# A change to a kernel

A Trainium2 kernel in raw Bass. Each change is traced through the code before it is run; then its result is given, and at the end why.

## The inputs

From the reference program:

~~~python
kernel_name = 'mk_prb_d1_jaxref_r4_de8ee5'
~~~

The reference program's inputs, by name, type and shape:

~~~text
L0_attn_X: float32 [8, 512, 256]
L0_attn_Wq: float32 [16, 256, 128]
L0_attn_bq: float32 [16, 128]
L0_attn_Wk: float32 [16, 256, 128]
L0_attn_bk: float32 [16, 128]
L0_attn_Wv: float32 [16, 256, 64]
L0_attn_bv: float32 [16, 64]
L0_attn_Wo: float32 [1024, 256]
L0_attn_bo: float32 [256]
L0_attn_gamma: float32 [256]
L0_attn_beta: float32 [256]
L0_attn_lam: float32 []
L0_ffn_switch_w: float32 [256, 8]
L0_ffn_switch_b: float32 [8]
L0_ffn_w1: float32 [8, 256, 1024]
L0_ffn_b1: float32 [8, 1024]
L0_ffn_w2: float32 [8, 1024, 256]
L0_ffn_b2: float32 [8, 256]
~~~

## The kernel

This version passes the check below. Parts that the changes do not touch are left out, as marked.

~~~python
from contextlib import ExitStack
import concourse.bass as bass
from concourse import mybir
F32 = mybir.dt.float32
F32R = mybir.dt.float32r
I32 = mybir.dt.int32
U32 = mybir.dt.uint32
ALU = mybir.AluOpType
ACT = mybir.ActivationFunctionType
AXX = mybir.AxisListType.X
P, LOG_P = 128, 7
B, S, E = 8, 512, 256
H, D = 16, 64
T = B * S
NT = T // P
KT = E // P
EPS = 1e-5
SCALE = float(D) ** -0.5
OUT_SCALE = 1.0 - 0.8
NE, F = 8, 1024
FT = F // P
FFN_TILE = 256
PAIR_TILES, HALF_TILES = T // FFN_TILE, NE - 1
FFN_TILES = PAIR_TILES + HALF_TILES
PAIR_SLOTS = PAIR_TILES * FFN_TILE
SLOTS = PAIR_SLOTS + HALF_TILES * P
FS = FFN_TILE // P
PAIRS = H // 2
QT = S // P
# ... lines 30 to 43 left out
MOMENT_STEPS, RECIPROCAL_STEP = 9, 5
def moments_first(nc, step, stats, mom):
    v = nc.vector
    mean, dif, ve, rec = (mom[:, k, :] for k in (0, 2, 3, 4))
    v.tensor_tensor(mean, stats[:, :, 1], stats[:, :, 4], ALU.add)
    v.tensor_tensor(dif, stats[:, :, 1], stats[:, :, 4], ALU.subtract)
    step(v.tensor_tensor(ve, stats[:, :, 2], stats[:, :, 5], ALU.add))
    v.tensor_scalar(mean, mean, 0.5, None, ALU.mult)
    v.tensor_scalar(dif, dif, 0.5, None, ALU.mult)
    step(v.tensor_scalar(ve, ve, 1.0 / E, EPS, ALU.mult, ALU.add))
    step(v.tensor_tensor(dif, dif, dif, ALU.mult))
    step(v.tensor_tensor(ve, ve, dif, ALU.add))
    step(v.reciprocal(rec, ve))
def moments_second(nc, dve, step, mom, s_root, roots):
    v = nc.vector
    rstd, dif, ve, root = (mom[:, k, :] for k in (1, 2, 3, 5))
    dve.wait_ge(s_root, roots)
    step(v.tensor_tensor(dif, root, root, ALU.mult))
    step(v.tensor_tensor(dif, dif, ve, ALU.mult))
    step(v.tensor_scalar(dif, dif, -0.5, 1.5, ALU.mult, ALU.add))
    step(v.tensor_tensor(rstd, root, dif, ALU.mult))
GROUP = 2 * P
GROUPS = T // GROUP
TURNS = ((0, 2), (2, 9), (9, 16))
# ... lines 68 to 75 left out
def front_stage(nc, ins, wp_d, xn_d, oW_d, oP_d, consts, slot_u, prob, tile_expert, token, ahead, s_ost):
    with ExitStack() as ctx:
        def sb(name, shape, dt=F32):
            return ctx.enter_context(nc.sbuf_tensor(name, shape, dt))
        def ps(name, shape):
            return ctx.enter_context(nc.psum_tensor(name, shape, F32))
        def sem(name):
            return ctx.enter_context(nc.semaphore(name))
# ... lines 84 to 121 left out
        moment_tiles, (ex,) = then([(f"stats{i}", [P, c, 6], F32) for i, c in enumerate(counts)]
                                + [(f"mom{i}", [P, 7, c], F32) for i, c in enumerate(counts)],
                                [("e", [P, EX, 2, S], F32)])
        stats, mom = moment_tiles[0:len(TURNS)], moment_tiles[len(TURNS):]
# ... lines 126 to 128 left out
        (xin,), pTs = then([("xin", [P, NT, E], F32)],
# ... lines 130 to 145 left out
        s_const, s_sw, s_bias = sem("n_const"), sem("n_sw"), sem("n_bias")
        s_x = [sem(f"n_x{n}") for n in range(GROUPS)]
        s_xst, s_stat, s_m, s_root, s_xn = sem("n_xst"), sem("n_stat"), sem("n_mom"), sem("n_root"), sem("n_xn")
        s_xnd = sem("n_xnd")
        s_xtr, s_xT, s_swhi, s_swlo = sem("n_xtr"), sem("n_xT"), sem("n_swhi"), sem("n_swlo")
        s_raw, s_rawv = [sem(f"w_raw{a}") for a in range(2)], [sem(f"w_rawv{a}") for a in range(2)]
        s_wvhi, s_wvlo = sem("w_vhi"), sem("w_vlo")
        s_wqs = sem("w_qs")
        s_wqhi, s_wqlo, s_wst = sem("w_qhi"), sem("w_qlo"), [sem(f"w_st{j}") for j in range(2)]
        s_ones, s_slots, s_hot, s_table, s_token, s_hot_dve = (sem(f"r_{x}") for x in ("ones", "slots", "hot", "table", "token", "hot_dve"))
        s_marks = sem("r_marks")
        s_lg, s_rd, s_re, s_rank, s_route = sem("r_lg"), sem("r_dve"), sem("r_exp"), sem("r_rank"), sem("r_route")
        s_w, s_wv = [sem(f"a_w{j}") for j in range(2)], [sem(f"a_wv{a}") for a in range(2)]
        s_dup = [[sem(f"a_dup{j}{u}") for u in range(2)] for j in range(2)]
        s_xhi, s_xlo = sem("a_xhi"), sem("a_xlo")
        s_proj, s_hi, s_lo, s_vp, s_v = sem("a_proj"), sem("a_hi"), sem("a_lo"), sem("a_vp"), sem("a_v")
        s_score, s_max, s_exp = sem("a_score"), sem("a_max"), sem("a_exp")
        s_rec, s_e2, s_comb = sem("a_rec"), sem("a_e2"), sem("a_comb")
        s_tr, s_pT, s_pv, s_ohi, s_o = sem("a_tr"), sem("a_pT"), sem("a_pv"), sem("a_ohi"), sem("a_o")
        s_lam, s_bq = sem("a_lam"), sem("a_bq")
# ... lines 166 to 190 left out
        def one_hot(engine, c, s_done):
            engine.tensor_scalar(low_hot_of(c), marks[:, 0:P], line[:, c:c + 1], None, ALU.is_equal)
            engine.tensor_scalar(high_hot[:, c, :], marks[:, M_HIGH:M_HIGH + SC], column[:, c:c + 1],
                                 consts[:, C_TOKEN + c:C_TOKEN + c + 1], ALU.is_equal, ALU.mult).then_inc(s_done, 1)
# ... lines 195 to 214 left out
        def normed(n):
            if n in ACT_GROUPS:
                return s_xn, 2 * ACT_GROUPS.index(n) + 2
            return s_xnd, 2 * DVE_GROUPS.index(n) + 2
# ... lines 219 to 223 left out
        def _(sp):
# ... lines 225 to 293 left out
            for n in range(9, GROUPS):
# ... lines 295 to 342 left out
        def _(pool):
            def split_x(quarter):
# ... lines 345 to 351 left out
                nc.gpsimd.tensor_tensor(xl[:, :, quarter * P:(quarter + 1) * P], x, hi.bitcast(F32), ALU.subtract
                                        ).then_inc(s_xlo, 1)
            def low_v(pair):
                pool.wait_ge(s_wvhi, pair + 1)
                nc.gpsimd.tensor_tensor(wv_of(pair, 1), wv_of(pair, 1, wv_raw), wv_of(pair, 0).bitcast(F32),
                                        ALU.subtract).then_inc(s_wvlo, 1)
            def store_xn(n):
                pool.wait_ge(*normed(n))
                pool.dma_start(xn_v[n], xin[:, 2 * n:2 * n + 2, :]).then_inc(s_xst, 16)
            def low_qk(pair, half):
                pool.wait_ge(s_wqhi, 2 * pair + half + 1)
                j, a, b = pair % 2, half * HALF, (half + 1) * HALF
                nc.gpsimd.tensor_tensor(w[j][:, 1, a:b], raw[j][:, a:b], w[j][:, 0, a:b].bitcast(F32),
                                        ALU.subtract).then_inc(s_wqlo, 1)
            for e in range(NE):
                last_op = nc.gpsimd.memset(weight[:, e:e + 1], float(NE - e))
            last_op.then_inc(s_ones, 1)
            low_qk(0, 0)
            pool.wait_ge(s_xhi, 1)
            nc.gpsimd.tensor_tensor(xl[:, :, 0:S], xT[:, :, 0:S], xh[0][:, :, :].bitcast(F32), ALU.subtract
# ... lines 372 to 375 left out
            nc.gpsimd.tensor_tensor(wv[0][:, 1, :, 2 * P:WVC], sw[:, :, :], wv[0][:, 0, :, 2 * P:WVC].bitcast(F32),
                                    ALU.subtract).then_inc(s_swlo, 1)
# ... lines 378 to 382 left out
            for n in range(7, GROUPS):
                store_xn(n)
            for g in range(STEPS):
# ... lines 386 to 391 left out
                nc.gpsimd.tensor_scalar(e2, e2, rrec[:, g % 4, 1:2], lam[:, 0:1], ALU.mult, ALU.mult).then_inc(s_e2, 1)
# ... lines 393 to 416 left out
            for s in range(FS):
                ahead.gather(pool, 1, s)
        @block.scalar
        def _(act):
# ... lines 421 to 435 left out
            def root(i):
                act.wait_ge(s_m, FIRST_SHIFT * i + RECIPROCAL_STEP)
                nc.scalar.activation(mom[i][:, 5, :], mom[i][:, 4, :], ACT.Sqrt).then_inc(s_root, 1)
            def normalise(n):
                i = turn_of(n)
                act.wait_ge(s_m, FIRST_SHIFT * (i + 1))
                for s in range(2):
                    c = 2 * (n - TURNS[i][0]) + s
                    tile = xin[:, 2 * n + s, :]
                    nc.scalar.activation(tile, tile, ACT.Identity, bias=mom[i][:, 6, c:c + 1],
                                         scale=mom[i][:, 1, c:c + 1]).then_inc(s_xn, 1)
# ... lines 447 to 460 left out
            def copy_pT(g):
                pair, st = g // TPP, g % TPP
                act.wait_ge(s_tr, g + 1)
                if g == 0:
                    act.wait_ge(s_xst, 16 * GROUPS)
# ... lines 466 to 477 left out
            root(0)
# ... lines 479 to 490 left out
            root(1)
# ... lines 492 to 503 left out
            root(2)
# ... lines 505 to 514 left out
            for n in range(11, GROUPS):
                evacuate(n)
            for g in range(STEPS):
# ... lines 518 to 525 left out
                for m in range(2):
# ... lines 527 to 533 left out
                    nc.scalar.activation(ex[:, g % EX, m, :], p_score[g % 2][:, m, :], ACT.Exp,
                                         bias=nmax[:, g % 2, m:m + 1],
                                         accum_out=rsum[:, g % 4, m:m + 1]).then_inc(s_exp, 1)
# ... lines 537 to 572 left out
        def _(dve):
            vec = nc.vector
            done = {i: 0 for i in range(len(TURNS))}
            def step_of(i):
                def step(ins_):
                    done[i] += 1
                    ins_.then_inc(s_m, 1)
                    dve.wait_ge(s_m, FIRST_SHIFT * i + done[i])
                return step
            def statistics(i):
                a, b = TURNS[i]
                for n in range(a, b):
                    dve.wait_ge(s_x[n], 16)
                    for s in range(2):
                        vec.bn_stats(stats[i][:, 2 * (n - a) + s, :], xin[:, 2 * n + s, :]).then_inc(s_stat, 1)
                dve.wait_ge(s_stat, 2 * b)
                moments_first(nc, step_of(i), stats[i], mom[i])
            def shift_and_scale(i):
                step = step_of(i)
                moments_second(nc, dve, step, mom[i], s_root, i + 1)
                step(vec.scalar_tensor_tensor(out=mom[i][:, 6, :], in0=mom[i][:, 0, :], scalar=-1.0,
                                              in1=mom[i][:, 1, :], op0=ALU.mult, op1=ALU.mult))
            def normalise(n):
                i = turn_of(n)
                for s in range(2):
                    c = 2 * (n - TURNS[i][0]) + s
                    tile = xin[:, 2 * n + s, :]
                    vec.tensor_scalar(tile, tile, mom[i][:, 0, c:c + 1], mom[i][:, 1, c:c + 1],
                                      ALU.subtract, ALU.mult).then_inc(s_xnd, 1)
            def routing():
                done = [0]
                def step(ins_):
                    done[0] += 1
                    ins_.then_inc(s_rd, 1)
                def ready():
                    dve.wait_ge(s_rd, done[0])
                dve.wait_ge(s_lg, NT)
                step(vec.tensor_reduce(col[:, :], lg[:, :, :], AXX, ALU.max))
                yield
                ready()
                step(vec.tensor_tensor(lg[:, :, :], lg[:, :, :], col[:, :].unsqueeze(2).to_broadcast(tne),
                                       ALU.subtract))
# ... lines 615 to 619 left out
                step(vec.tensor_reduce(den[:, :], exr[:, :, :], AXX, ALU.add))
                yield
                ready()
                step(vec.reciprocal(prob[:, :], den[:, :]))
                yield
                dve.wait_ge(s_ones, 2)
                step(vec.tensor_tensor(exr[:, :, :], oh[:, :, :], weight[:, :].unsqueeze(1).to_broadcast(tne),
                                       ALU.mult))
                yield
                ready()
                step(vec.tensor_reduce(col[:, :], exr[:, :, :], AXX, ALU.max))
                yield
                ready()
                step(vec.tensor_tensor(oh[:, :, :], exr[:, :, :], col[:, :].unsqueeze(2).to_broadcast(tne),
                                       ALU.is_equal))
                yield
                assert done[0] == ONEHOT
                dve.wait_ge(s_rank, 1)
                cnt = pC.rearrange("p t e -> p e t")
                for e in range(NE):
                    last_op = vec.tensor_tensor_scan(inc[:, e, :], ones[:, 0:NT], cnt[:, e, :], 0.0,
                                                     ALU.mult, ALU.add)
                step(last_op)
                yield
                ready()
                step(vec.tensor_tensor(exc[:, :, :], inc[:, :, :], cnt, ALU.subtract))
                yield
                ready()
                step(vec.tensor_tensor(lg[:, :, :], pR, exc[:, :, :].rearrange("p e t -> p t e"), ALU.add))
# ... lines 649 to 652 left out
                step(vec.tensor_tensor(units_of, count.to_broadcast(eu),
                                       marks[:, M_UNIT:M_PAIR].unsqueeze(1).to_broadcast(eu), ALU.is_gt))
                yield
                ready()
                step(vec.tensor_reduce(units[:, :], units_of, AXX, ALU.add))
                yield
                ready()
                step(vec.tensor_tensor(pairs_of, count.to_broadcast(ep),
# ... lines 661 to 663 left out
                step(vec.tensor_reduce(pairs[:, :], pairs_of, AXX, ALU.add))
                yield
                ready()
                step(vec.tensor_tensor_scan(pair_end[:, :], ones[:, 0:NE], pairs[:, :], 0.0, ALU.mult, ALU.add))
# ... lines 668 to 671 left out
                step(vec.tensor_tensor(pair_base[:, :], pair_end[:, :], pairs[:, :], ALU.subtract))
                yield
                ready()
                step(vec.scalar_tensor_tensor(out=less[:, :], in0=pair_base[:, :], scalar=float(PAIR_TILES),
                                              in1=pair_stop[:, :], op0=ALU.min, op1=ALU.subtract))
                yield
                ready()
                step(vec.scalar_tensor_tensor(out=singles[:, :], in0=less[:, :], scalar=float(FS), in1=units[:, :],
                                              op0=ALU.mult, op1=ALU.add))
# ... lines 681 to 685 left out
                step(vec.tensor_tensor_scan(single_end[:, :], ones[:, 0:NE], singles[:, :], 0.0, ALU.mult, ALU.add))
                yield
                step(vec.tensor_scalar(limit[:, :], less[:, :], -float(FFN_TILE), None, ALU.mult))
                yield
                ready()
                step(vec.tensor_tensor(single_at[:, :], single_end[:, :], singles[:, :], ALU.subtract))
                yield
                ready()
                step(vec.tensor_scalar(single_at[:, :], single_at[:, :], float(P), float(PAIR_SLOTS), ALU.mult, ALU.add))
                yield
                ready()
                step(vec.tensor_tensor(single_at[:, :], single_at[:, :], limit[:, :], ALU.subtract))
                yield
                ready()
                step(vec.scalar_tensor_tensor(out=shift[:, :], in0=pair_base[:, :], scalar=float(FFN_TILE),
                                              in1=single_at[:, :], op0=ALU.mult, op1=ALU.subtract))
                yield
                ready()
                step(vec.tensor_tensor(exr[:, :, :], lg[:, :, :], limit[:, :].unsqueeze(1).to_broadcast(tne), ALU.is_lt))
                yield
                ready()
                step(vec.tensor_tensor(exr[:, :, :], exr[:, :, :], shift[:, :].unsqueeze(1).to_broadcast(tne), ALU.mult))
                yield
                step(vec.tensor_tensor(lg[:, :, :], lg[:, :, :], single_at[:, :].unsqueeze(1).to_broadcast(tne), ALU.add))
                yield
                ready()
                step(vec.tensor_tensor(lg[:, :, :], lg[:, :, :], exr[:, :, :], ALU.add))
                yield
                ready()
                step(vec.tensor_tensor(lg[:, :, :], lg[:, :, :], oh[:, :, :], ALU.mult))
                yield
                ready()
                step(vec.tensor_reduce(col[:, :], lg[:, :, :], AXX, ALU.add))
# ... lines 719 to 729 left out
                vec.scalar_tensor_tensor(out=line[:, :], in0=column[:, :], scalar=-float(P), in1=col[:, :],
                                         op0=ALU.mult, op1=ALU.add).then_inc(s_slots, 1)
                yield
                for ends, a, b in ((pair_end, 0, PAIR_TILES), (single_end, PAIR_TILES, FFN_TILES)):
                    fe = [P, b - a, NE]
                    step(vec.tensor_tensor(past[:, a:b, :], ends[:, :].unsqueeze(1).to_broadcast(fe),
                                           consts[:, C_T + a:C_T + b].unsqueeze(2).to_broadcast(fe), ALU.is_le))
                    yield
                ready()
                step(vec.tensor_reduce(te_f[:, :], past, AXX, ALU.add))
# ... lines 740 to 746 left out
            def low_part(pair, what):
# ... lines 748 to 751 left out
                vec.scalar_tensor_tensor(out=parts[what[0]][u][:, 1, :], in0=bank_of(pair, what)[:, :], scalar=b,
                                         in1=parts[what[0]][u][:, 0, :].bitcast(F32),
                                         op0=ALU.add, op1=ALU.subtract).then_inc(s_lo, 1)
            def add_bv(n):
# ... lines 756 to 759 left out
                rows = bv[:, 2 * P * (it % QT):2 * P * (it % QT + 1)]
                banks = v_banks(n)
                if not with_logits(n):
                    vec.tensor_tensor(v[it % 2][:, 2 * half:2 * half + 2, :],
                                      banks[0][0].rearrange("p (t d) -> p t d", d=2 * P),
                                      rows.unsqueeze(1).to_broadcast([P, 2, 2 * P]), ALU.add).then_inc(s_v, 1)
                    return
                for s, (bank, o) in enumerate(banks):
                    t = n // PAIRS * QT + 2 * half + s
                    vec.tensor_tensor(lg[:, t, :], bank[:, 2 * P:WVC], swb[:, :], ALU.add).then_inc(s_lg, 1)
                    last_op = vec.tensor_tensor(v[it % 2][:, 2 * half + s, :], bank[:, 0:2 * P], rows, ALU.add)
                last_op.then_inc(s_v, 1)
            def reciprocals(g):
                dve.wait_ge(s_exp, 2 * g + 2)
                vec.reciprocal(rrec[:, g % 4, :], rsum[:, g % 4, :]).then_inc(s_rec, 1)
            def combine(g):
# ... lines 776 to 779 left out
                vec.scalar_tensor_tensor(out=pm[:, g % 4, :], in0=ex[:, g % EX, 0, :], scalar=rrec[:, g % 4, 0:1],
                                         in1=ex[:, g % EX, 1, :], op0=ALU.mult, op1=ALU.add).then_inc(s_comb, 1)
            def low_o(pair):
                dve.wait_ge(s_ohi, parted(pair))
                vec.tensor_tensor(oT[:, 1, :], p_pv[:, :], oT[:, 0, :].bitcast(F32), ALU.subtract
                                  ).then_inc(s_o, 1)
# ... lines 786 to 792 left out
            vec.tensor_scalar(bias[:, :, 0:2], bias[:, :, 0:2], SCALE, None, ALU.mult).then_inc(s_bq, 1)
            vec.tensor_scalar(lam[:, :], lam[:, :], -1.0, None, ALU.mult).then_inc(s_lam, 1)
# ... lines 795 to 800 left out
            for n in range(9, GROUPS):
# ... lines 802 to 805 left out
            for g in range(STEPS):
# ... lines 807 to 810 left out
                vec.tensor_reduce(nmax[:, g % 2, :], p_score[g % 2][:, :, :], AXX, ALU.max,
# ... lines 812 to 821 left out
                if st == 2 and pair >= 2 and not whole(pair - 2):
                    low_o(pair - 2)
# ... lines 824 to 835 left out
            assert next(route_on, "over") == "over"
# ... lines 837 to 840 left out
            def w1_low(n):
                for k in range(KT):
                    dve.wait_ge(ahead.s_w1hi, KT * n + k + 1)
                    w1p = ahead.tiles["w1p"][n]
                    vec.tensor_tensor(w1p[:, 1, k, :], ahead.tiles["w1"][n][:, k, :], w1p[:, 0, k, :].bitcast(F32),
                                      ALU.subtract).then_inc(ahead.s_w1lo, 1)
            w1_low(0)
            low_o(NPAIRS - 2)
            dve.wait_ge(ahead.s_xhi, 1)
            vec.tensor_tensor(ahead.xsp[0][:, 1, :, :], ahead.p_x[0][:, :, :], ahead.xsp[0][:, 0, :, :].bitcast(F32),
                              ALU.subtract).then_inc(ahead.s_xlo, 1)
            w1_low(1)
        @block.tensor
        def _(pe):
            def transpose_x(n):
                pe.wait_ge(*normed(n))
                if n >= 4:
                    pe.wait_ge(s_xT, n - 3)
                for k in range(KT):
                    for s in range(2):
                        last_op = nc.tensor.transpose(pX[n % 4][:, k, s * P:(s + 1) * P],
                                                      xin[:, 2 * n + s, k * P:(k + 1) * P], ident)
                last_op.then_inc(s_xtr, 1)
# ... lines 864 to 869 left out
            def project(pair, what):
# ... lines 871 to 894 left out
                for k in range(KT):
                    for c, (a, b) in enumerate(((0, 0), (0, 1), (1, 0))):
                        last_op = nc.tensor.matmul(bank[:, :], weights(j, a, what[0], u, k), x_part(batch, b, k, 0, S),
                                                   start=(k == 0 and c == 0), stop=(k == KT - 1 and c == 2))
                last_op.then_inc(s_proj, 1)
            def values(n):
# ... lines 901 to 913 left out
                for s, (bank, o) in enumerate(v_banks(n)):
                    c = (2 * half + s) * P
                    for k in range(KT):
                        for i, (a, b) in enumerate(((0, 0), (0, 1), (1, 0))):
                            last_op = nc.tensor.matmul(bank[:, o:o + columns], x_part(batch, a, k, c, c + P),
                                                       wv[it % 2][:, b, k, 0:columns],
                                                       start=(k == 0 and i == 0), stop=(k == KT - 1 and i == 2))
                last_op.then_inc(s_vp, 1)
            def scores(g):
# ... lines 923 to 928 left out
                for m in range(2):
                    for part in range(2):
                        last_op = nc.tensor.matmul(p_score[g % 2][:, m, :],
                                                   qs[j][u][:, m, qt * P:(qt + 1) * P], ks[j][u][:, m, part, :],
                                                   start=(part == 0), stop=(part == 1))
                last_op.then_inc(s_score, 1)
            def transposes(g):
# ... lines 936 to 940 left out
                for k in range(QT):
                    last_op = nc.tensor.transpose(p_tr[:, k, :], pm[:, g % 4, k * P:(k + 1) * P], ident)
                last_op.then_inc(s_tr, 1)
            def times_v(pair, key_tiles):
# ... lines 945 to 952 left out
                for k in key_tiles:
                    for u in range(2):
                        c = j * P + u * D
                        last_op = nc.tensor.matmul(p_pv[u * D:(u + 1) * D, :], v[it % 2][:, k, c:c + D],
                                                   pT[j][u][:, k, :], start=(k == 0), stop=(k == QT - 1))
                if key_tiles[-1] == QT - 1:
                    last_op.then_inc(ahead.s_last_pv if pair == NPAIRS - 1 else s_pv, 1)
            def find_tokens(quarter):
# ... lines 961 to 965 left out
                for c in range(NT // 4 * quarter, NT // 4 * (quarter + 1)):
                    last_op = nc.tensor.matmul(p_token, low_hot_of(c), high_hot[:, c, :],
                                               start=(c == 0), stop=(c == NT - 1))
                if quarter == 3:
                    last_op.then_inc(s_table, 1)
            def first_transposes():
                pe.wait_ge(s_token, 1)
                pe.wait_ge(ahead.landed["xs"][0], 16 * FS)
                for k in range(KT):
                    for s in range(FS):
                        last_op = nc.tensor.transpose(ahead.p_x[0][:, k, s * P:(s + 1) * P],
                                                      ahead.tiles["xs"][0][s][:, k * P:(k + 1) * P], ident)
                last_op.then_inc(ahead.s_tr, 1)
# ... lines 979 to 989 left out
            for n in range(11, GROUPS):
                transpose_x(n)
            pe.wait_ge(s_xT, GROUPS)
# ... lines 993 to 1019 left out
class Ahead:
    def __init__(self, nc, ins, xn_d, tile_expert, token, oT, warm, sem):
        sems = {k: [sem(f"f_{k}{j}") for j in range(2)] for k in ("xs", "w1", "w2", "b1", "b2")}
        self.oT, self.warm = oT, warm
        self.s_tr, self.s_xhi, self.s_xlo = sem("f_tr"), sem("f_xhi"), sem("f_xlo")
        self.s_w1hi, self.s_w1lo = sem("f_w1hi"), sem("f_w1lo")
        self.s_last_pv, self.s_last_hi, self.s_last_lo = sem("a_last_pv"), sem("a_last_hi"), sem("a_last_lo")
        self.nc, self.ins, self.xn_d, self.tile_expert, self.token, self.landed = nc, ins, xn_d, tile_expert, token, sems
        self.rest = [P, FS * 2 * E + 2 * FT + 2 * E]
        self.p_last = None
        with ExitStack() as early:
            def two(name, shape, dt=F32):
                return [early.enter_context(nc.sbuf_tensor(f"{name}_{j}", shape, dt)) for j in range(2)]
            self.tiles = {"w1p": two("w1p", [P, 2, KT, F], F32R), "w1": two("w1", [P, KT, F]),
                          "w2": two("w2", [P, FT, E])}
            self.tiles["xs"] = [two(f"xs{j}", [P, E]) for j in range(FS)]
            self.tiles["b1"], self.tiles["b2"] = two("b1", [P, FT]), two("b2", [P, E])
            two("w2p_place", [P, 2, FT, E])
            self.xsp = two("xsp", [P, 2, KT, FFN_TILE], F32R)
        with ExitStack() as early:
            for bank in range(6):
                early.enter_context(nc.psum_tensor(f"bank{bank}", [P, S], F32))
            self.p_x = [early.enter_context(nc.psum_tensor(f"p_x{j}", [P, KT, FFN_TILE], F32)) for j in range(2)]
# ... lines 1043 to 1050 left out
    def gather(self, pool, n, s):
        c = n * FS + s if n < PAIR_TILES else PAIR_TILES * (FS - 1) + n
        pool.indirect_dma_start(
            out=self.tiles["xs"][n % 2][s][:, :], out_offset=None, in_=self.xn_d,
            in_offset=bass.IndirectOffsetOnAxis(ap=self.token[:, c:c + 1], axis=0)
        ).then_inc(self.landed["xs"][n % 2], 16)
def ffn_and_output_stage(nc, ins, ys_d, oW_d, oP_d, consts, tile_expert, slot_u, prob, ahead, s_oT, out):
    with ExitStack() as ctx:
        def sb(name, shape, dt=F32):
            return ctx.enter_context(nc.sbuf_tensor(name, shape, dt))
        def ps(name, shape):
            return ctx.enter_context(nc.psum_tensor(name, shape, F32))
        def sem(name):
# ... lines 1064 to 1069 stand in the diff
            with ExitStack() as early:
                was = [early.enter_context(nc.sbuf_tensor(*x)) for x in first]
            return was, [ctx.enter_context(nc.sbuf_tensor(*x)) for x in second]
        w1p, w1, w2, b1, b2, xs = (ahead.tiles[k] for k in ("w1p", "w1", "w2", "b1", "b2", "xs"))
        sb("w1p_home", [P, 2, KT, F])
        op0 = sb("op0", o_shape, F32R)
        of = [sb(f"of{c}", [P, WHOLE, G]) for c in range(2)]
        sb("of_home", [P, 2 * (KT * F - WHOLE * G)])
        op1 = sb("op1", o_shape, F32R)
        sb("loads_home", ahead.rest)
        w2p = [sb(f"w2p_{j}", [P, 2, FT, E], F32R) for j in range(2)]
        xsp, p_x = ahead.xsp, ahead.p_x
        sb("xsp_home", [P, 2, 2, KT, FFN_TILE])
        (h,), acc = then([("h", [P, HG, 2, FFN_TILE], F32)], [(f"acc{r}", [P, 2, E], F32) for r in range(R)])
        hp0 = sb("hp0", [P, 2, FT, FFN_TILE], F32R)
        (hp1,), (op2,) = then([("hp1", [P, 2, FT, FFN_TILE], F32R)], [("op2", o_shape, F32R)])
        hp, op = [hp0, hp1], [op0, op1, op2]
        y = [sb(f"y{j}", [P, FS, E]) for j in range(2)]
        wo, wop = sb("wo", [P, PAIRS, E]), sb("wop", [P, 2, PAIRS, E], F32R)
        BO_LOW = 32
        rows, bo_rows, bop = sb("rows", [P, 3, E]), sb("bo_rows", [P, E]), sb("bop", [P, E], F32R)
        ones, ones_r = sb("out_ones", [P, P]), sb("ones_r", [P, P], F32R)
# ... lines 1092 to 1099 stand in the diff
        p_o = p_x + [ps(f"p_o{a}", [P, 2, E]) for a in range(2)]
        ps("p_x_home", [P, 2 * S])
        def sems(name):
            return [sem(f"{name}{j}") for j in range(2)]
        s_xs, s_w1, s_w2, s_b1, s_b2 = (ahead.landed[k] for k in ("xs", "w1", "w2", "b1", "b2"))
# ... lines 1105 to 1114 stand in the diff
        s_hhi, s_hlo = sem("f_hhi"), sem("f_hlo")
        s_w2hi, s_w2lo, s_w2lo_dve = sem("f_w2hi"), sem("f_w2lo"), sem("f_w2lo_dve")
        ident = consts[:, C_ID:C_ID + P]
        ys_v = ys_d[0:PAIR_SLOTS, :].rearrange("(n s p) e -> n p s e", s=FS, p=P)
        THREE = ((0, 0), (0, 1), (1, 0))
        X_AT, HALF_F = 1, FT // 2
        LOOPED = FFN_TILES - 1
        LOOP_END = PAIR_TILES // 2 - 2
        assert LOOPED % 2 == 0 and PAIR_TILES % 2 == 0
        def op_free(engine, n):
# ... lines 1125 to 1131 left out
            else:
                engine.wait_ge(s_oy, n - OPS + 1)
        class Turn:
            def __init__(self, n, j, half, exact):
# ... lines 1136 to 1138 left out
                self.fs, self.fs_next, self.fs_before = (width(n + d) if exact else FS for d in (0, 1, -1))
# ... lines 1140 to 1163 left out
        def _(sp):
# ... lines 1165 to 1186 left out
            def store(n, j, fs):
                sp.wait_ge(s_yb, n + 1)
                if fs == 1:
                    a = PAIR_SLOTS + (n - PAIR_TILES) * P
                    sp.dma_start(ys_d[a:a + P, :], y[j][:, 0, :]).then_inc(s_st[j], 16)
                else:
                    sp.dma_start(ys_v[bass.ds(n, 1)].rearrange("a p s e -> (a p) s e"), y[j][:, :, :]
                                 ).then_inc(s_st[j], 16)
# ... lines 1195 to 1198 left out
            def load_x(n):
                if n >= R:
                    sp.wait_ge(s_out, 2 * (n - R) + 2)
                sp.dma_start(x[n % R][:, :, :], x_v[n]).then_inc(s_x[n % R], 16)
# ... lines 1203 to 1207 left out
            def load_parts(n):
                op_free(sp, n)
                for c in range(2):
                    sp.dma_start(op[n % OPS][:, c, WHOLE:PAIRS, :].bitcast(F32), oP_v[:, c, :, n * G:(n + 1) * G]
                                 ).then_inc(s_op[n % OPS], 16)
            def first_of_output():
                sp.dma_start(wo[:, :, :], ins["wo"]).then_inc(s_wo, 16)
                sp.dma_start(rows[:, :, :], ins["out_rows"]).then_inc(s_rows_in, 16)
                sp.wait_ge(s_oT, 16 * B * PAIRS)
                for n in range(R):
# ... lines 1218 to 1228 left out
            def store_out(n):
                sp.wait_ge(s_out, 2 * n + 2)
                sp.dma_start(out_v[n], acc[n % R][:, :, :]).then_inc(s_ost[n % R], 16)
            for n in range(GROUPS):
                if n + OPS < GROUPS:
                    load_whole(n + OPS)
                    load_parts(n + OPS)
                if n >= 2:
                    store_out(n - 2)
                    if n - 2 + R < GROUPS:
                        load_x(n - 2 + R)
            store_out(GROUPS - 2)
            store_out(GROUPS - 1)
            for r in range(R):
                sp.wait_ge(s_ost[r], 16 * (GROUPS // R))
            sp.wait_ge(s_st[0], 16 * (LOOPED // 2 + 1))
            sp.wait_ge(s_st[1], 16 * (LOOPED // 2))
        @block.gpsimd
        def _(pool):
# ... lines 1248 to 1253 left out
            for n in range(FFN_TILES):
# ... lines 1255 to 1260 left out
                nc.gpsimd.tensor_tensor(w2p[j][:, 1, 0:f, :], w2[j][:, 0:f, :], w2p[j][:, 0, 0:f, :].bitcast(F32),
                                        ALU.subtract).then_inc(s_w2lo, 1)
            def add_beta(n):
                pool.wait_ge(s_x[n % R], 16 * (n // R + 1))
                nc.gpsimd.tensor_tensor(x[n % R][:, :, :], x[n % R][:, :, :],
                                        beta.unsqueeze(1).to_broadcast([P, 2, E]), ALU.add).then_inc(s_xb, 1)
            def fetch(n):
                r = n % R
                if n >= R:
                    pool.wait_ge(s_base, 2 * (n - R) + 2)
# ... lines 1271 to 1277 left out
            for n in range(R):
                add_beta(n)
            pool.wait_ge(s_st[0], 16 * (LOOPED // 2 + 1))
            pool.wait_ge(s_st[1], 16 * (LOOPED // 2))
            for n in range(GROUPS):
                fetch(n)
                if n >= R:
                    add_beta(n)
        @block.scalar
        def _(act):
# ... lines 1288 to 1292 left out
            def body(t):
# ... lines 1294 to 1297 left out
                for g in range(HG):
# ... lines 1299 to 1307 left out
                    if g == X_AT and t.first():
                        x_high(1, 1, True, FS)
                if t.has(1) and not t.first():
                    x_high(n + 1, 1 - j, not t.after(1), t.fs_next)
                if not t.first():
                    act.wait_ge(s_w2[j], 16 * (t.half + 1))
                    nc.scalar.copy(w2p[j][:, 0, :, :], w2[j][:, :, :]).then_inc(s_w2hi, 1)
                if t.exact and n == 1:
                    act.wait_ge(ahead.s_last_pv, 1)
# ... lines 1317 to 1325 stand in the diff
                act.wait_ge(s_bo, 2)
                nc.scalar.copy(bop[:, :], bo_rows[:, :]).then_inc(s_wohi, 1)
            def high_o(n):
                act.wait_ge(s_of[n % 2], 16 * (n // 2 + 1))
                op_free(act, n)
                nc.scalar.copy(op[n % OPS][:, 0, 0:WHOLE, :], of[n % 2][:, :, :]).then_inc(s_ohi, 1)
            turns(body, after_third=output_weights)(act)
# ... lines 1333 to 1344 stand in the diff
            def x_low(n, j, fs):
                dve.wait_ge(s_xhi, n + 1)
                v.tensor_tensor(xsp[j][:, 1, :, 0:fs * P], p_x[j][:, :, 0:fs * P],
                                xsp[j][:, 0, :, 0:fs * P].bitcast(F32), ALU.subtract).then_inc(s_xlo, 1)
            def w1_high(n, j, half, k, fresh):
                if k == 0:
                    dve.wait_ge(s_w1[j], 16 * (half + 1))
                    if not fresh:
                        dve.wait_ge(s_h, HG * (n - 1))
                v.tensor_copy(w1p[j][:, 0, k, :], w1[j][:, k, :]).then_inc(s_w1hi, 1)
            def w1_low(n, j, k):
                dve.wait_ge(s_w1hi, KT * n + k + 1)
                v.tensor_tensor(w1p[j][:, 1, k, :], w1[j][:, k, :], w1p[j][:, 0, k, :].bitcast(F32),
                                ALU.subtract).then_inc(s_w1lo, 1)
            def add_b2(n, j, half, fresh, fs):
                dve.wait_ge(s_y, n + 1)
                dve.wait_ge(s_b2[j], 16 * (half + 1))
                if not fresh:
                    dve.wait_ge(s_st[j], 16 * half)
                v.tensor_tensor(y[j][:, 0:fs, :], p_y[j][:, 0:fs, :],
                                b2[j][:, :].unsqueeze(1).to_broadcast([P, fs, E]), ALU.add).then_inc(s_yb, 1)
            def body(t):
                n, j = t.n, t.j
                if t.first():
# ... lines 1369 to 1371 left out
                    v.tensor_tensor(w2p[0][:, 1, :, :], w2[0][:, :, :], w2p[0][:, 0, :, :].bitcast(F32), ALU.subtract
# ... lines 1373 to 1378 left out
                for g in range(HG):
# ... lines 1380 to 1382 left out
                    v.tensor_tensor(hp[j][:, 1, 2 * g:2 * g + 2, 0:t.fs * P], h[:, g, :, 0:t.fs * P],
                                    hp[j][:, 0, 2 * g:2 * g + 2, 0:t.fs * P].bitcast(F32), ALU.subtract
                                    ).then_inc(s_hlo, 1)
                    if g == X_AT and t.first():
                        x_low(1, 1, FS)
# ... lines 1388 to 1393 left out
                    x_low(n + 1, 1 - j, t.fs_next)
                if t.exact and n == 1:
                    dve.wait_ge(ahead.s_last_hi, 1)
                    v.tensor_tensor(ahead.oT[:, 1, :], ahead.p_last[:, :], ahead.oT[:, 0, :].bitcast(F32), ALU.subtract
                                    ).then_inc(ahead.s_last_lo, 1)
                if t.after(1):
                    add_b2(n - 1, 1 - j, t.half_before, not t.after(3), t.fs_before)
            assert HG == 2 * KT
# ... lines 1402 to 1408 stand in the diff
                                bop[BO_LOW:BO_LOW + 1, :].bitcast(F32), ALU.subtract).then_inc(s_bo, 1)
                v.tensor_tensor(wop[:, 1, :, :], wo[:, :, :], wop[:, 0, :, :].bitcast(F32), ALU.subtract
                                ).then_inc(s_wolo, 1)
            def low_o(n):
                dve.wait_ge(s_ohi, n + 1)
                v.tensor_tensor(op[n % OPS][:, 1, 0:WHOLE, :], of[n % 2][:, :, :],
                                op[n % OPS][:, 0, 0:WHOLE, :].bitcast(F32), ALU.subtract).then_inc(s_olo, 1)
            turns(body, after_third=output_weights)(dve)
            dve.wait_ge(s_w2hi, FFN_TILES)
            v.tensor_tensor(w2p[0][:, 1, HALF_F:FT, :], w2[0][:, HALF_F:FT, :], w2p[0][:, 0, HALF_F:FT, :].bitcast(F32),
                            ALU.subtract).then_inc(s_w2lo_dve, 1)
            for n in range(OPS):
                low_o(n)
            add_b2(FFN_TILES - 1, 0, LOOPED // 2, False, 1)
            def base(n):
                r = n % R
                dve.wait_ge(s_ff[r], 32 * (n // R + 1))
                dve.wait_ge(s_xb, n + 1)
                for s in range(2):
# ... lines 1428 to 1476 stand in the diff
                pe.wait_ge(s_xs[j], 16 * FS * (half + 1) if fs == FS else 16 * (PAIR_TILES // 2 * (FS - 1) + half + 1))
                if not fresh:
                    pe.wait_ge(s_xlo, n - 1)
                for k in range(KT):
                    for s in range(fs):
                        last_op = nc.tensor.transpose(p_x[j][:, k, s * P:(s + 1) * P],
                                                      xs[j][s][:, k * P:(k + 1) * P], ident)
                last_op.then_inc(s_tr, 1)
            def hidden(t):
# ... lines 1486 to 1488 left out
                for g in range(HG):
                    if t.after(1) or g >= 2:
                        pe.wait_ge(s_gelu, (n * HG + g - 1) * 2)
                    for f in range(2 * g, 2 * g + 2):
                        for k in range(KT):
                            for c, (a, b) in enumerate(THREE):
                                last_op = nc.tensor.matmul(
# ... lines 1496 to 1498 left out
                    last_op.then_inc(s_h, 1)
                    if g == X_AT and t.first():
                        transposes(1, 1, 0, True, FS)
            def outputs(n, j, fresh, fs):
# ... lines 1503 to 1506 left out
                for s in range(fs):
                    for f in range(FT):
                        for c, (a, b) in enumerate(THREE):
                            last_op = nc.tensor.matmul(
                                p_y[j][:, s, :], hp[j][:, a, f, s * P:(s + 1) * P], w2p[j][:, b, f, :],
                                start=(f == 0 and c == 0), stop=(f == FT - 1 and c == 2))
                last_op.then_inc(s_y, 1)
# ... lines 1514 to 1518 left out
                    outputs(t.n - 1, 1 - t.j, not t.after(3), t.fs_before)
            turns(body)(pe)
            pe.wait_ge(s_w2lo_dve, 1)
            outputs(FFN_TILES - 1, 0, False, 1)
            pe.wait_ge(s_wohi, 4)
            pe.wait_ge(s_wolo, 1)
            for n in range(GROUPS):
                c, r = n % OPS, n % R
# ... lines 1527 to 1533 stand in the diff
                        for i, (e, f) in enumerate(THREE):
                            last_op = nc.tensor.matmul(
                                p_o[r][:, s, :], op[c][:, e, k, s * P:(s + 1) * P], wop[:, f, k, :],
                                start=False, stop=(k == PAIRS - 1 and i == 2))
                last_op.then_inc(s_oy, 1)
def build(nc, ins, out):
    wp_d = nc.dram_tensor("weight_parts_scratch", [PAIRS, P, 2, WPAIR], F32).ap()
    xn_d = nc.dram_tensor("xn_scratch", [T, E], F32).ap()
    ys_d = nc.dram_tensor("ys_scratch", [SLOTS, E], F32).ap()
    oW_d = nc.dram_tensor("oT_whole_scratch", [WHOLE, P, T], F32).ap()
    oP_d = nc.dram_tensor("oT_parts_scratch", [PAIRS - WHOLE, P, 2, T], F32).ap()
    with ExitStack() as ctx:
        def sb(name, shape, dt=F32):
            return ctx.enter_context(nc.sbuf_tensor(name, shape, dt))
# ... lines 1548 to 1553 left out
        ahead = Ahead(nc, ins, xn_d, tile_expert, token, oT, warm, lambda name: ctx.enter_context(nc.semaphore(name)))
        front_stage(nc, ins, wp_d, xn_d, oW_d, oP_d, consts, slot_u, prob, tile_expert, token, ahead, s_oT)
        ffn_and_output_stage(nc, ins, ys_d, oW_d, oP_d, consts, tile_expert, slot_u, prob, ahead, s_oT, out)
def kernel(L0_attn_X, L0_attn_Wq, L0_attn_bq, L0_attn_Wk, L0_attn_bk, L0_attn_Wv, L0_attn_bv, L0_attn_Wo,
# ... lines 1558 to 1577 left out
    arrays = {
        "x": a(L0_attn_X).reshape(T, E),
# ... lines 1580 to 1590 left out
        "w2": a(L0_ffn_w2).reshape(NE, FT, P, E).transpose(0, 2, 1, 3),
        "b1": a(L0_ffn_b1).reshape(NE, FT, P).transpose(0, 2, 1),
        "b2": np.broadcast_to(a(L0_ffn_b2)[:, None, :], (NE, P, E)),
        "wo": a(L0_attn_Wo).reshape(PAIRS, P, E).transpose(1, 0, 2),
# ... lines 1595 to 1599 left out
    out = nc.dram_tensor("out", [T, E], F32, kind="ExternalOutput").ap()
    build(nc, ins, out)
    r = run_bass_kernel_spmd(nc, [{"in_" + k: x for k, x in arrays.items()}], core_ids=[0])
    return r.results[0]["out"].reshape(B, S, E)
~~~

## The check

Each version is built for the chip and then run in the instruction-level simulator with its race detector on. The run must end, and the outputs must be finite and agree with the reference within bounds. A version can fail by a data race, a semaphore race, a deadlock, NaN or inf, wrong values, a read of memory that it has not written, or a refusal by the build. The simulator fills memory that was never written with NaN and refuses most reads of bytes that still belong to an earlier tile.

## Change 1, to the kernel above

~~~diff
--- before.py
+++ after.py
@@ -1064,6 +1064,8 @@
             return ctx.enter_context(nc.semaphore(name))
         HG = FT // 2
         G, R, GROUPS = 2 * P, 4, T // (2 * P)
+        OUT_TURNS = [(n, n + 1) for n in range(0, GROUPS - 2, 2)] + [(GROUPS - 2,), (GROUPS - 1,)]
+        STEPS_OF_TURN = 6
         OPS = 3
         o_shape = [P, 2, PAIRS, G]
         def then(first, second):
@@ -1092,8 +1094,9 @@
         gamma, beta = rows[:, 1, :], rows[:, 2, :]
         x = [sb(f"x{r}", [P, 2, E]) for r in range(R)]
         ff = [[sb(f"ff{r}{s}", [P, E]) for s in range(2)] for r in range(R)]
-        ostats = [sb(f"ostats{a}", [P, 4, 6]) for a in range(2)]
+        squares = [y[1][:, s, :] for s in range(FS)]
         mom = [sb(f"omom{a}", [P, 6, 4]) for a in range(2)]
+        wo_mean, bo_mean = sb("wo_mean", [P, PAIRS]), sb("bo_mean", [P, 1])
         warm = ahead.warm
         p_h = [ps(f"p_h{a}", [P, 2, FFN_TILE]) for a in range(2)]
         p_y = [ps(f"p_y{j}", [P, FS, E]) for j in range(2)]
@@ -1105,10 +1108,11 @@
         s_st = sems("f_st")
         s_wo, s_rows_in, s_ones, s_scaled = sem("o_wo"), sem("o_rows"), sem("o_ones"), sem("o_scaled")
         s_wohi, s_wolo, s_bo = sem("o_wohi"), sem("o_wolo"), sem("o_bo")
+        s_mean, s_centred = sem("o_mean"), sem("o_centred")
         s_op, s_of = [sem(f"o_op{c}") for c in range(OPS)], [sem(f"o_of{c}") for c in range(2)]
         s_ohi, s_olo = sem("o_hi"), sem("o_lo")
         s_x, s_ff, s_ost = ([sem(f"o_{w}{r}") for r in range(R)] for w in ("x", "ff", "st"))
-        s_oy, s_bn, s_d, s_root = sem("o_y"), sem("o_bn"), sem("o_d"), sem("o_root")
+        s_oy, s_sq, s_d, s_root = sem("o_y"), sem("o_sq"), sem("o_d"), sem("o_root")
         s_xb, s_base, s_t, s_out = sem("o_xb"), sem("o_base"), sem("o_t"), sem("o_out")
         s_h, s_gelu, s_y, s_yb = sem("f_h"), sem("f_gelu"), sem("f_y"), sem("f_yb")
         s_tr, s_xhi, s_xlo, s_w1hi, s_w1lo = ahead.s_tr, ahead.s_xhi, ahead.s_xlo, ahead.s_w1hi, ahead.s_w1lo
@@ -1317,9 +1321,8 @@
                     act.wait_ge(s_oT, 16 * (B * PAIRS - 1))
                     nc.scalar.copy(ahead.oT[:, 0, :], ahead.p_last[:, :]).then_inc(ahead.s_last_hi, 1)
             def output_weights():
-                act.wait_ge(s_wo, 16)
+                act.wait_ge(s_centred, 2)
                 nc.scalar.copy(wop[:, 0, :, :], wo[:, :, :]).then_inc(s_wohi, 1)
-                act.wait_ge(s_rows_in, 16)
                 nc.scalar.copy(bop[:, :], rows[:, 0, :]).then_inc(s_wohi, 1)
                 act.wait_ge(s_ones, 1)
                 nc.scalar.copy(ones_r[:, :], ones[:, :]).then_inc(s_wohi, 1)
@@ -1333,12 +1336,25 @@
             for n in range(OPS):
                 high_o(n)
             nc.scalar.activation(warm[:, :], consts[:, 0:4], ACT.Sqrt)
-            for q in range(GROUPS // 2):
-                for n in (2 * q + OPS, 2 * q + OPS + 1):
-                    if n < GROUPS:
-                        high_o(n)
-                act.wait_ge(s_d, MOMENT_STEPS * q + RECIPROCAL_STEP)
-                nc.scalar.activation(mom[q % 2][:, 5, :], mom[q % 2][:, 4, :], ACT.Sqrt).then_inc(s_root, 1)
+            def square(n, i, k):
+                act.wait_ge(s_oy, n + 1)
+                if n == 0:
+                    act.wait_ge(s_st[1], 16 * (LOOPED // 2))
+                for s in range(2):
+                    if n >= 1:
+                        act.wait_ge(s_sq, 2 * n + s - 1)
+                    nc.scalar.activation(squares[s], p_o[n % R][:, s, :], ACT.Square,
+                                         accum_out=mom[i % 2][:, 0, 2 * k + s:2 * k + s + 1]).then_inc(s_sq, 1)
+            def root(i, c):
+                act.wait_ge(s_d, STEPS_OF_TURN * i + 2)
+                nc.scalar.activation(mom[i % 2][:, 3, 0:c], mom[i % 2][:, 2, 0:c], ACT.Sqrt).then_inc(s_root, 1)
+            for i, groups in enumerate(OUT_TURNS):
+                for k, n in enumerate(groups):
+                    square(n, i, k)
+                    if n == groups[-1]:
+                        root(i, 2 * len(groups))
+                    if n + OPS < GROUPS:
+                        high_o(n + OPS)
         @block.vector
         def _(dve):
             v = nc.vector
@@ -1402,7 +1418,19 @@
             def output_weights():
                 dve.wait_ge(s_rows_in, 16)
                 v.tensor_scalar(rows[:, 1:3, :], rows[:, 1:3, :], OUT_SCALE, None, ALU.mult).then_inc(s_scaled, 1)
+                dve.wait_ge(s_wo, 16)
+                v.tensor_reduce(wo_mean[:, :], wo[:, :, :], AXX, ALU.add).then_inc(s_mean, 1)
+                v.tensor_reduce(bo_mean[:, :], rows[:, 0, :], AXX, ALU.add).then_inc(s_mean, 1)
+                dve.wait_ge(s_mean, 2)
+                v.tensor_scalar(wo_mean[:, :], wo_mean[:, :], 1.0 / E, None, ALU.mult).then_inc(s_mean, 1)
+                v.tensor_scalar(bo_mean[:, :], bo_mean[:, :], 1.0 / E, None, ALU.mult).then_inc(s_mean, 1)
+                dve.wait_ge(s_mean, 4)
+                v.tensor_tensor(wo[:, :, :], wo[:, :, :], wo_mean[:, :].unsqueeze(2).to_broadcast([P, PAIRS, E]),
+                                ALU.subtract).then_inc(s_centred, 1)
+                v.tensor_scalar(rows[:, 0, :], rows[:, 0, :], bo_mean[:, 0:1], None, ALU.subtract
+                                ).then_inc(s_centred, 1)
                 dve.wait_ge(s_wohi, 2)
+                dve.wait_ge(s_centred, 2)
                 dve.wait_ge(s_ones, 2)
                 v.tensor_copy(bo_rows[0:1, :], bop[0:1, :].bitcast(F32)).then_inc(s_bo, 1)
                 v.tensor_tensor(bo_rows[BO_LOW:BO_LOW + 1, :], rows[BO_LOW:BO_LOW + 1, 0, :],
@@ -1428,49 +1456,51 @@
                     v.scalar_tensor_tensor(out=x[r][:, s, :], in0=ff[r][s][:, :],
                                            scalar=prob[:, 2 * n + s:2 * n + s + 1], in1=x[r][:, s, :],
                                            op0=ALU.mult, op1=ALU.add).then_inc(s_base, 1)
-            def normed(n):
-                r, m = n % R, mom[n // 2 % 2]
+            def times_gamma(n):
+                r = n % R
+                dve.wait_ge(s_oy, n + 1)
                 if n >= R:
                     dve.wait_ge(s_ost[r], 16 * (n // R))
-                for s in range(2):
-                    k = 2 * (n % 2) + s
-                    v.scalar_tensor_tensor(out=acc[r][:, s, :], in0=p_o[r][:, s, :], scalar=m[:, 0, k:k + 1],
-                                           in1=gamma, op0=ALU.subtract, op1=ALU.mult).then_inc(s_t, 1)
-            def result(n):
-                r, m = n % R, mom[n // 2 % 2]
-                dve.wait_ge(s_t, 2 * n + 2)
+                v.tensor_tensor(acc[r][:, :, :], p_o[r][:, :, :], gamma.unsqueeze(1).to_broadcast([P, 2, E]), ALU.mult
+                                ).then_inc(s_t, 1)
+            def result(n, m, k):
+                r = n % R
+                dve.wait_ge(s_t, n + 1)
                 dve.wait_ge(s_base, 2 * n + 2)
                 for s in range(2):
-                    k = 2 * (n % 2) + s
-                    v.scalar_tensor_tensor(out=acc[r][:, s, :], in0=acc[r][:, s, :], scalar=m[:, 1, k:k + 1],
+                    v.scalar_tensor_tensor(out=acc[r][:, s, :], in0=acc[r][:, s, :],
+                                           scalar=m[:, 5, 2 * k + s:2 * k + s + 1],
                                            in1=x[r][:, s, :], op0=ALU.mult, op1=ALU.add).then_inc(s_out, 1)
-            for q in range(GROUPS // 2):
-                a = q % 2
+            for i, groups in enumerate(OUT_TURNS):
+                m = mom[i % 2]
+                total, ve, rec, near, dif, rstd = (m[:, row, 0:2 * len(groups)] for row in range(6))
                 done = [0]
                 def step(ins_):
                     done[0] += 1
                     ins_.then_inc(s_d, 1)
-                    dve.wait_ge(s_d, MOMENT_STEPS * q + done[0])
-                    if done[0] == RECIPROCAL_STEP:
-                        if 2 * q + OPS < GROUPS:
-                            low_o(2 * q + OPS)
-                        base(2 * q)
-                        base(2 * q + 1)
-                for c in range(2):
-                    n = 2 * q + c
-                    dve.wait_ge(s_oy, n + 1)
-                    for s in range(2):
-                        last_op = v.bn_stats(ostats[a][:, 2 * c + s, :], p_o[n % R][:, s, :])
-                    last_op.then_inc(s_bn, 1)
-                dve.wait_ge(s_bn, 2 * q + 2)
-                moments_first(nc, step, ostats[a], mom[a])
-                moments_second(nc, dve, step, mom[a], s_root, q + 1)
-                for c in range(2):
-                    normed(2 * q + c)
-                if 2 * q + OPS + 1 < GROUPS:
-                    low_o(2 * q + OPS + 1)
-                for c in range(2):
-                    result(2 * q + c)
+                    dve.wait_ge(s_d, STEPS_OF_TURN * i + done[0])
+                for n in groups:
+                    times_gamma(n)
+                    if n != groups[-1] and n + OPS < GROUPS:
+                        if n >= 2:
+                            base(n)
+                        low_o(n + OPS)
+                dve.wait_ge(s_sq, 2 * groups[-1] + 2)
+                step(v.tensor_scalar(ve, total, 1.0 / E, EPS, ALU.mult, ALU.add))
+                step(v.reciprocal(rec, ve))
+                for n in groups:
+                    if not (n >= 2 and n != groups[-1] and n + OPS < GROUPS):
+                        base(n)
+                if groups[-1] + OPS < GROUPS:
+                    low_o(groups[-1] + OPS)
+                dve.wait_ge(s_root, i + 1)
+                step(v.tensor_tensor(dif, near, near, ALU.mult))
+                step(v.tensor_tensor(dif, dif, ve, ALU.mult))
+                step(v.tensor_scalar(dif, dif, -0.5, 1.5, ALU.mult, ALU.add))
+                step(v.tensor_tensor(rstd, near, dif, ALU.mult))
+                assert done[0] == STEPS_OF_TURN
+                for k, n in enumerate(groups):
+                    result(n, m, k)
         @block.tensor
         def _(pe):
             def transposes(n, j, half, fresh, fs):
@@ -1527,7 +1557,8 @@
                 pe.wait_ge(s_op[c], 32 * (n // OPS + 1))
                 pe.wait_ge(s_olo, n + 1)
                 if n >= R:
-                    pe.wait_ge(s_t, 2 * (n - R) + 2)
+                    pe.wait_ge(s_t, n - R + 1)
+                    pe.wait_ge(s_sq, 2 * (n - R) + 2)
                 for s in range(2):
                     nc.tensor.matmul(p_o[r][:, s, :], ones_r[:, :], bop[:, :], start=True, stop=False)
                     for k in range(PAIRS):
~~~

### Trace

1. The hunks in order.
 - `OUT_TURNS`, `STEPS_OF_TURN`: the turns are (0,1), (2,3) ... (12,13), (14), (15), with GROUPS = 16.
 - `ostats` goes; `squares` aliases `y[1]`; `wo_mean` and `bo_mean` are new.
 - Semaphores: `s_mean`, `s_centred`, `s_sq` come and `s_bn` goes.
 - ACT `output_weights` waits `s_centred` 2.
 - ACT `square`, `root` and `high_o` run in a new order over `p_o`, `mom`, `op`.
 - DVE `output_weights` centres `wo` and `rows[:, 0, :]`.
 - DVE has `times_gamma`, `result` and the new moment loop over `acc`, `mom`, `x`.
 - PE waits on `s_t` n-R+1 and on `s_sq` 2(n-R)+2.

2. Space. `ostats` freed 2*4*6*4 = 192 bytes; `wo_mean` takes 32 and `bo_mean` 4. The total does not grow.

3. Is `y[1]` free for `squares`? FFN_TILES = 23 and LOOPED = 22. Odd tiles 1..21 make 11 stores of `y[1]`, so `s_st[1]` ends at 176. `act.wait_ge(s_st[1], 16 * (LOOPED // 2))` waits exactly 176 before the first square. The last `add_b2` writes `y[0]`. Between squares, n=1 s=0 waits `s_sq` 1, the write by n=0 s=0; n=1 s=1 waits 2. Both write-after-write pairs are ordered.

4. Centring. DVE waits `s_rows_in` 16 and `s_wo` 16, reduces, waits `s_mean` 2, scales, waits 4, then subtracts with `s_centred` +1 twice. Each read follows a completed write. ACT waits 2 before copying `wo` and `rows[:, 0, :]`; DVE's low parts follow `dve.wait_ge(s_centred, 2)`. `gamma` and `beta` are rows 1 and 2, disjoint from row 0. The mean over E of the projection is linear in Wo and bo, so removing both row means makes its mean zero, and the sum of squares over E is the variance. The values hold.

5. Can ACT and DVE now block each other in `output_weights`? DVE waits only for loads before giving `s_centred`; ACT then gives `s_wohi`, for which DVE waited already. Both run after the third turn. The printed DVE body waits on ACT work of the same turn, not past it. The turn driver is left out, but the printed lines show no cycle.

6. Moment rows. `total, ve, rec, near, dif, rstd` are rows 0..5. ACT's accumulator writes row 0, `root` reads row 2 and writes row 3, and `result` reads row 5. The widths are 4, or 2 in the last two turns. DVE waits `s_sq` 2*groups[-1]+2: 4 in turn 0, 16 in turn 3, 32 in turn 8. `root(i)` waits 6i+2: 2, 20, 50. Six steps per turn agree with the constant.

7. Reuse of `mom[i % 2]`. Squares of turn i+2 overwrite row 0 after ACT passed `root(i)`, which waited for step 2 of turn i, so step 1 had read row 0. `root(i+2)` overwrites row 3 only after `s_d` reached 6(i+2)+2. DVE overwrites row 2 after `s_root` i+1. Closed.

8. Turn 0 by hand. ACT: square 0, high_o 3, square 1, root 0 (`s_d` 2), high_o 4. DVE: gamma 0, low_o 3 (`s_ohi` 4), gamma 1, `s_sq` 4, two steps, base 0 and 1, low_o 4 (`s_ohi` 5), `s_root` 1, four steps, results. Group 1 was given to PE by the first `OPS` low parts, so `s_oy` 2 needs nothing later. PE group 4 needs `s_t` 1 and `s_sq` 2. There is no cycle.

9. Turn 2, n=4: gamma 4 waits `s_ost[0]` 16. SP iteration 2 loads group 5 (`op_free` gives `s_oy` 3), then `store_out(0)` needs `s_out` 2, given in turn 0. n=5 needs store 1 from iteration 3, where `load_parts(6)` needs `s_oy` 4. `load_whole`'s waits are left out; low_o 3 and 4 were in turn 0, low_o 5 and 6 in turn 1. Base 4 needs `load_x(4)`, issued in iteration 2 after result 0. Last turns: base 12 is early, base 13, 14, 15 late, each once; low_o 15 comes in the turn of 12. No hang is found.

10. Overlay of `acc` on `h`. gamma 0 now writes `acc[0]` after `s_oy` 1. PE reached that after `outputs(FFN_TILES - 1, ...)`, which follows all hidden work and waits on `s_hlo` for DVE's own `h` reads in the loop. For `acc[r]` at n >= 4 the store is waited for. Closed.

11. Do PE's rewrites of `p_o` wait for both readers? n=4 waits `s_t` 1 (gamma 0) and `s_sq` 2 (both squares 0); n=15 waits 12 and 24. Both readers are covered.

12. Who orders the two readers? `p_o[r]` is [P, 2, E] fp32, 2*256*4 = 2048 bytes, one whole bank. ACT: `act.wait_ge(s_oy, n + 1)` and then `activation(squares[s], p_o[n % R][:, s, :], ACT.Square`. DVE: `dve.wait_ge(s_oy, n + 1)` and then `v.tensor_tensor(acc[r][:, :, :], p_o[r][:, :, :]`. Both are released by the same increment. `times_gamma` has no wait on `s_sq`, and `square` has none on `s_t`. The removed code read this bank with DVE alone (`bn_stats`, then `normed`).

13. Could another wait separate them? For n=0, ACT waits also for `s_st[1]`, whose stores are normally long past. For n=1, DVE has `low_o(3)` between the gammas, which waits `s_ohi` 4, given by ACT just before square 1; so both then stand at `s_oy` 2 and start close together. For n=5, gamma 5 follows low_o 7, which waits for high_o 7; ACT goes straight to square 5. For n=15 both wait for `s_oy` 16. No edge runs from one read to the other in either direction, and the `s_sq` wait comes after gamma.

14. Does a read beside a read matter? The Trainium skill's page on PSUM says that two engines among TensorE, ScalarE and VectorE in one bank and quadrant at once raise PSUM_COLLISION, a ScalarE read with a VectorE read included, and that the readers mostly get wrong data. It asks for guards by bank and quadrant. Both reads here cover 128 partitions, hence all four quadrants. Elsewhere the printed pairs that share a bank are ordered: `x_low` waits `s_xhi`, and the front's `low_o` waits `s_ohi`. These two reads are the exception.

15. Weighing. Centring, the moment counts, buffer reuse, PE's guards and the slot waits all close. The one open fault is the unordered ACT and DVE access to the bank of `p_o[n % R]`, in all 16 groups, first possible at group 0 and nearly simultaneous from group 1. The bytes are only read, so a detector that looks at bytes alone would let it by, and that is the main chance of a pass. The forecast is a PSUM bank conflict.

Verdict before the run: it fails with a data race (chance of passing: 42 in 100).

### Result

The version failed with a data race.

~~~text
PsumBankConflict: PSUM bank conflict (core 0): Activation READ(p_x0) and the earlier DVE READ(p_x0) both use PSUM bank 6, partitions 0-31, and nothing orders them: the earlier instruction is DVE instruction #2347 and engine Activation is only synchronized with DVE instructions through #2343.
Prior Instruction I-24808 : DVE TensorTensor wait:S[o_y]>=1 out=[dt.float32@acc0_set:[[512, 128], [1, 512]]] in=[dt.float32@p_x0_set:[[512, 128], [1, 512]], dt.float32@rows_set+256:[[768, 128], [0, 2], [1, 256]]] op=AluOpType.mult  update:S[o_t]++1
Current Instruction I-24258 : ACT Activation wait:S[f_st1]>=176 out=[dt.float32@y1_set:[[512, 128], [1, 256]], dt.float32@omom0_set:[[24, 128], [1, 1]]] in=[dt.float32@p_x0_set:[[512, 128], [1, 256]], 0, 1, 0] func=ActivationFunctionType.Square  update:S[o_sq]++1
~~~

## Trying a fix

Step 12 found it: DVE's `TensorTensor` (`wait:S[o_y]>=1`) and ACT's `Square` (`wait:S[f_st1]>=176`) both read `p_x0`, bank 6, unordered: #2347 against #2343. One reader must wait for the other. DVE should wait for `s_sq`, since it consumes both squares later anyway.

~~~diff
--- before.py
+++ after.py
@@ -1460,4 +1460,5 @@
                 r = n % R
                 dve.wait_ge(s_oy, n + 1)
+                dve.wait_ge(s_sq, 2 * n + 2)
                 if n >= R:
                     dve.wait_ge(s_ost[r], 16 * (n // R))
~~~

`s_sq` reaches 2n + 2 only after both squares of group n, so every bank has one reader at a time; PE still waits for both before it rewrites. The risk is a cycle. Before gamma n, DVE has passed `low_o(n + 2)`, where one exists, and every earlier `s_root`, so square n needs nothing further from DVE. Group 0 adds only stores whose data precede it. A hidden fault in centring or in left-out waits remains possible. Chance of passing: 86 in 100.

The patched version passed the check.

The run confirms that the patch cures the data race and that the added wait causes no deadlock in the simulator; the patched version was not run on a chip. It gives up the overlap of `times_gamma(n)` with that group's squares. `s_oy` in `times_gamma` and PE's `s_sq` wait are now implied by other waits. That the group-0 stores cannot block rests partly on the left-out turn driver.

## Why change 1 failed

Two reads by different engines in one PSUM bank and partition quadrant need an order, even though neither changes a byte. The checker's message applies this rule, and the Trainium skill's page on PSUM gives it. Before the change VectorE alone read these banks after the matmuls, in `bn_stats` and then `normed`, so its own queue kept the reads apart.

When the reads overlap on a chip, PSUM_COLLISION is raised and the readers mostly get wrong data, near the edge of the overlap even without the error being raised. This kernel's overlap on a chip is not run.

The trace in hindsight. The forecast was right. Steps 12 to 14 decided it, and they hold. The result settles the doubt in step 15 whether a detector would pass two reads: it reports them, at group 0. Conflicts in the later groups follow from the code but are not run. Steps 5 and 9 left the turn driver and the waits of `load_whole` open; the patched version ends, which bears out their finding of no hang for its own order, while the failing version stopped earlier.

To carry over. When a change gives a second engine part of the work on a PSUM result, check that a semaphore orders the two engines' accesses to the same bank and quadrant, reads included, since a shared wait on the matmul orders neither against the other.
